# A change to a kernel

A Trainium2 kernel in raw Bass. Each change is traced through the code before it is run; then its result is given, and at the end why.

## The inputs

From the reference program:

~~~python
kernel_name = 'mk_vit_tower_cls_d2_tok_img1024_r4_85823e'
~~~

The reference program's inputs, by name, type and shape:

~~~text
x: float32 [8, 256, 64, 2]
cls_tok: float32 [1, 1, 256]
L0_tok_log_dt: float32 [256]
L0_tok_inv_A_real: float32 [256, 64]
L0_tok_A_imag: float32 [256, 64]
L0_tok_B_ri: float32 [256, 64, 2]
L0_attn_W_qkv: float32 [256, 768]
L0_attn_b_qkv: float32 [768]
L0_attn_W_proj: float32 [256, 256]
L0_attn_b_proj: float32 [256]
L0_ffn_Wr: float32 [256, 8]
L0_ffn_W1: float32 [8, 256, 384]
L0_ffn_W2: float32 [8, 384, 256]
L0_ffn_W3: float32 [8, 256, 384]
L1_attn_in_proj_w: float32 [768, 256]
L1_attn_in_proj_b: float32 [768]
L1_attn_out_proj_w: float32 [256, 256]
L1_attn_out_proj_b: float32 [256]
L1_attn_Qp_w: float32 [64, 256]
L1_attn_Qp_b: float32 [64]
L1_attn_Kp_w: float32 [64, 256]
L1_attn_Kp_b: float32 [64]
L1_attn_Vp_w: float32 [256, 256]
L1_attn_Vp_b: float32 [256]
L1_attn_lam: float32 []
L1_attn_ff1_w: float32 [1024, 256]
L1_attn_ff1_b: float32 [1024]
L1_attn_ff2_w: float32 [256, 1024]
L1_attn_ff2_b: float32 [256]
L1_attn_ln1_g: float32 [256]
L1_attn_ln1_b: float32 [256]
L1_attn_ln2_g: float32 [256]
L1_attn_ln2_b: float32 [256]
L1_ffn_w_gate: float32 [704, 256]
L1_ffn_w_up: float32 [704, 256]
L1_ffn_w_down: float32 [256, 704]
~~~

## The kernel

This version passes the check below. Parts that the changes do not touch are left out, as marked.

~~~python
import math
from contextlib import ExitStack
import concourse.bass as bass
from concourse import mybir
ALU = mybir.AluOpType
ACT = mybir.ActivationFunctionType
AX = mybir.AxisListType
F32 = mybir.dt.float32
I32 = mybir.dt.int32
U32 = mybir.dt.uint32
ds = bass.ds
P = 128
# ... lines 13 to 15 left out
NST = 64
TOK = HID + 1
# ... lines 18 to 21 left out
class Steps:
    def __init__(self, eng, sem, per_unit=0):
        self.eng, self.sem, self.per = eng, sem, per_unit
        self.base, self.before, self.n = 0, 0, 0
    def begin(self):
        self.before, self.n = self.base + self.n, 0
    def unit(self, u):
        self.base, self.n = self.before + u * self.per, 0
    def end(self):
        assert self.n == self.per, (self.sem, self.n, self.per)
    def after(self, units):
        self.base, self.n = self.before + units * self.per, 0
    def __call__(self, ins):
        ins.then_inc(self.sem, 1)
        self.n += 1
        return self.base + self.n
    def wait(self):
        self.eng.wait_ge(self.sem, self.base + self.n)
# ... lines 40 to 78 left out
def tokenizer(nc, mem, io, loads, sem, sb, pb):
# ... lines 80 to 108 left out
    (loaded, x_in, vst, pst, chain, g_re, g_im, g_sb, g_ps, w16, powers16, powers_v, powers_p, powers_a, u_re, u_im,
     u_act, q_block, k_ps, k_sb, t_ps, t_sb, begun, cls_in, fetched, eye, emptied) = (sem("tk_" + n) for n in (
# ... lines 111 to 122 left out
    with nc.Block() as block:
        @block.sync
        def _(sp):
# ... lines 126 to 135 left out
            for dst, src in loads:
                sp.dma_start(dst, src).then_inc(fetched, 16)
# ... lines 138 to 179 left out
        def _(pool):
# ... lines 181 to 187 left out
            nc.gpsimd.affine_select(out=mem["eye8"][:, :, :], in_=mem["eye8"][:, :, :], compare_op=ALU.not_equal,
                                    fill=1.0, base=0, pattern=[[1, BATCH], [-1, BATCH]], channel_multiplier=0
# ... lines 190 to 214 left out
            for m, j in ((1, 1), (2, 2), (4, 3)):
# ... lines 216 to 218 left out
                for q, (u, v, op) in enumerate(((wr, wi, ALU.subtract), (wi, wr, ALU.add))):
# ... lines 220 to 239 left out
            def block_im(k, p, first):
                s.unit(k)
                if not first:
# ... lines 243 to 260 left out
        def _(dve):
# ... lines 262 to 334 left out
            def block_re(k, p, first):
                s.unit(k)
                if not first:
# ... lines 338 to 359 left out
        def _(pe):
            def products(k, p, first):
# ... lines 362 to 364 left out
                if not first:
# ... lines 366 to 369 left out
                for i in range(HB // 2):
                    for r in range(2):
                        for j in range(2):
                            for q in range(2):
                                rows = slice(q * NST, (q + 1) * NST)
                                outs = slice((2 * j + q) * NB, (2 * j + q + 1) * NB)
                                last = nc.tensor.matmul(ps[outs, p, i * n:(i + 1) * n],
                                                        QB[rows, p, r, j * HB // 2 + i, :],
                                                        U[rows, p, r, j * HB // 2 + i, :],
# ... lines 379 to 416 left out
        src, r, b = src[:, t, :], rstd[:, t:t + 1], nmr[:, t:t + 1]
    else:
        src, r, b = src[:, ds(t, 1), :], rstd[:, ds(t, 1)], nmr[:, ds(t, 1)]
    return nc.scalar.activation(out, src, ACT.Identity, bias=b, scale=r)
# ... lines 421 to 423 left out
        src, m, r = h[:, t, :], mv[:, t, 0:1], rstd[:, t:t + 1]
    else:
        src, m, r = h[:, ds(t, 1), :], mv[:, ds(t, 1), 0], rstd[:, ds(t, 1)]
# ... lines 427 to 445 left out
def banded_attention(nc, mem, w, loads, sem, sb, pb):
# ... lines 447 to 457 left out
    S = sb("ba_s", [P, 2, 2, TOK])
# ... lines 459 to 480 left out
    z = {n: sem("ba_" + n) for n in names}
    FIRST, REST = (slice(0, 2), slice(CLS, TILES)), (slice(2, CLS),)
    with nc.Block() as block:
        @block.sync
        def _(sp):
            for dst, src in loads:
                sp.dma_start(dst, src).then_inc(z["fetched"], 16)
# ... lines 488 to 525 left out
        def _(act):
# ... lines 527 to 552 left out
            def body(u, p, first, more):
# ... lines 554 to 556 left out
                if not first:
# ... lines 558 to 560 left out
                if not first:
# ... lines 562 to 590 left out
        def _(dve):
# ... lines 592 to 638 left out
            def body(u, p, first, more):
                s.base, s.n = s.before + (0 if first else (BAND + FINISH) * u - FINISH), 0
# ... lines 641 to 644 left out
                if not first:
# ... lines 646 to 651 left out
                if not first:
                    add(u - 1, 1 - p)
                assert s.n == BAND + (0 if first else FINISH)
# ... lines 655 to 663 left out
            s.base, s.n = s.before + (BAND + FINISH) * BATCH - FINISH, 0
# ... lines 665 to 693 left out
        def _(pe):
# ... lines 695 to 796 left out
            def body(u, p, first, more):
# ... lines 798 to 801 left out
                if not first:
                    turn_probs(u - 1, 1 - p)
                turn(u + 1)
                if not first:
# ... lines 806 to 808 left out
                if not first:
                    turn_out(u - 1)
                values(u + 1, 1 - p)
                if not first:
# ... lines 813 to 849 left out
def split_product(nc, out, lhs, rhs, start, stop):
    for i, (a, b) in enumerate(((0, 0), (0, 1), (1, 0))):
# ... lines 852 to 856 left out
NT = (2 * BATCH * TOK + NE * (P - 1)) // P
# ... lines 858 to 862 left out
def routed_experts(nc, mem, w, d, loads, sem, sb, pb):
    h, ident = mem["h"], mem["ident"]
    LOW, TAKEN = -3.0e38, -3.2e38
# ... lines 866 to 869 left out
    top = sb("ex_top", [P, TILES, 8])
    rep = sb("ex_rep", [P, TILES, 8])
# ... lines 872 to 876 left out
    before = sb("ex_before", [P, P])
# ... lines 878 to 888 left out
    base = sb("ex_base", [P, NE])
# ... lines 890 to 925 left out
    z = {n: sem("ex_" + n, n in ("scattered", "scattered_first")) for n in names}
    x_in = [sem("ex_x_in%d" % b) for b in range(XBUFS)]
    y_out = [sem("ex_y_out%d" % b) for b in range(3)]
    def rows_of(t):
        return BATCH if t == CLS else P
    with nc.Block() as block:
        @block.sync
        def _(sp):
            for dst, src in loads:
                sp.dma_start(dst, src).then_inc(z["fetched"], 16)
            sp.wait_ge(z["owned"], 1)
            rows = [None] * NT
            def load(t):
                if t == FULL:
                    sp.wait_ge(z["owned"], 2)
                rows[t] = nc.sync.value_load(row_i[0:1, t:t + 1], min_val=0, max_val=(ROW_TILES - 1) * P)
# ... lines 942 to 947 left out
                sp.dma_start(xin[:, t % XBUFS, :], x_rows[ds(rows[t], P), :]).then_inc(x_in[t % XBUFS], 16)
# ... lines 949 to 959 left out
        def _(pool):
# ... lines 961 to 966 left out
            s(g.affine_select(out=before[:, :], in_=before[:, :], compare_op=ALU.is_ge, fill=0.0, base=-1,
                              pattern=[[1, P]], channel_multiplier=-1))
            s(g.affine_select(out=valid[:, CLS:TILES], in_=valid[:, CLS:TILES], compare_op=ALU.is_ge, fill=0.0,
                              base=BATCH - 1, pattern=[[0, 1]], channel_multiplier=-1))
            s(g.iota(nth[:, :], [[1, NT]], base=0, channel_multiplier=0, allow_small_or_imprecise_dtypes=True))
            s(g.iota(base[:, :], [[REGION * P, NE]], base=1, channel_multiplier=0, allow_small_or_imprecise_dtypes=True))
            s(g.iota(region[:, :], [[REGION, NE]], base=0, channel_multiplier=0, allow_small_or_imprecise_dtypes=True))
# ... lines 974 to 1023 left out
        def _(dve):
# ... lines 1025 to 1027 left out
            s(nc.vector.memset(rep[:, :, 2:8], LOW))
# ... lines 1029 to 1035 left out
            def choose(g):
# ... lines 1037 to 1041 left out
                for t in range(lo, hi):
                    s(nc.vector.max(out=top[:, t, :], in_=lg[:, t, :]))
                s.wait()
                s(nc.vector.tensor_copy(rep[:, lo:hi, 0:2], top[:, lo:hi, 0:2]))
                s.wait()
                for t in range(lo, hi):
                    s(nc.vector.match_replace(out=lr[:, t, :], in_to_replace=rep[:, t, :], in_values=lg[:, t, :],
                                              imm_value=TAKEN))
# ... lines 1050 to 1058 left out
            def place_rows(g):
                lo, hi = GROUPS[g]
                dve.wait_ge(z["rank_ps"], g + 1)
                s(tt(place[:, lo:hi, :], rank[:, lo:hi, :], bc(base[:, :], 1, hi - lo), ALU.add))
# ... lines 1063 to 1138 left out
            def differences():
                s(tt(wt[:, :, :], lg[:, :, 0:NE], top[:, :, 0:1].broadcast_to([P, TILES, NE]), ALU.subtract))
                s.wait()
                dve.sem_inc(z["d_ready"], 1)
            def packing():
                s(stt(delta[:, :], cum[:, 0:NE], float(P), base[:, :], ALU.mult, ALU.subtract))
                s(stt(jump[:, :], ahead[:, :], -float(FULL), cum[:, 0:NE], ALU.add, ALU.add))
                s(stt(limit[:, :], used[:, :], float(P), base[:, :], ALU.mult, ALU.add))
# ... lines 1147 to 1237 left out
        def _(pe):
            mm = nc.tensor.matmul
            def turn(u):
# ... lines 1241 to 1243 left out
                rows, tiles = (BATCH, 1) if u == BATCH else (P, 2)
                for t in range(tiles):
                    for k in range(KC):
                        last = nc.tensor.transpose(ps[:, XB + u % 2, k * 2 * P + t * P:k * 2 * P + t * P + rows],
                                                   xn[0:rows, 2 * u + t, k * P:(k + 1) * P],
                                                   ident[0:rows, 0:rows])
                last.then_inc(z["x_ps"], 1)
            def gate(u):
                pe.wait_ge(z["xs_ready"], u + 1)
                g = next(g for g, (lo, hi) in enumerate(GROUPS) if lo <= 2 * u < hi)
# ... lines 1254 to 1330 left out
def fused_attention(nc, mem, w, d, loads, sem, sb, pb):
    ident, zt, h = mem["ident"], mem["z"], mem["h"]
    pos_i, share, y_rows = mem["pos_i"], mem["share"], d["y_rows"]
    NH, DH, R, KEEP, FILL = 16, 16, 64, 51, 5
    ROUNDS = -(-KEEP // 8)
    LAST = KEEP - 8 * (ROUNDS - 1)
# ... lines 1337 to 1359 left out
    v = sb("fa_v", [P, 2, 2, NH, STRIP])
    v2 = sb("fa_v2", [P, 2, 2, SEQ])
    vc8 = sb("fa_vc8", [BATCH, 2 * SEQ])
    vcb = sb("fa_vcb", [NH, 2, SEQ])
    v2c = sb("fa_v2c", [P, 2, SEQ])
    vblk = sb("fa_vblk", [P, 2, NH, STRIP])
    nm = sb("fa_nm", [P, 2, NH])
    nms = sb("fa_nms", [P, 2, 2, 2, NH // 2])
    mT = sb("fa_mT", [NH, 2, SEQ])
    nmc = sb("fa_nmc", [NH, 1])
    pc = sb("fa_pc", [NH, TOK])
    pcT = sb("fa_pcT", [P, 2, 2, NH])
    eT = sb("fa_eT", [P, 8, 2 * SEQ])
    e0T = sb("fa_e0T", [P, 2, TOK])
    cx = sb("fa_cx", [P, 2, QUADS, TOKP])
    sm = sb("fa_sm", [P, 33])
    rs = sb("fa_rs", [P, 33])
    rsb = sb("fa_rsb", [P, QUADS, TOKP])
    ccT = sb("fa_ccT", [P, QUADS, BATCH])
    E2 = sb("fa_e2", [P, 2, W5])
    WK = sb("fa_wk", [P, 2, W5])
    s2row = sb("fa_s2row", [1, TOK])
    nm2 = sb("fa_nm2", [P, 2])
# ... lines 1383 to 1390 stand in the diff
    wT = sb("fa_wT", [P, 2, 2 * P])
    wTc = sb("fa_wTc", [P, 2 * P])
    wcm = sb("fa_wcm", [P, 2, BATCH, BATCH])
    d8 = sb("fa_d8", [BATCH, BATCH])
    sg = sb("fa_sg", [P, 2])
    sbo = sb("fa_sbo", [P, SEQ])
    dm = sb("fa_dm", [P, KC, NH])
    got = sb("fa_got", [P, 2, 2, SEQ])
    late = got[0:BATCH].rearrange("p t a n -> p (t a n)")
    E2c, WKc, s2c = late[:, 0:W5], late[:, W5:2 * W5], late[:, 2 * W5:2 * W5 + TOK]
    at = sb("fa_at", [P, 2, 2], U32)
    bs, av, dev = sb("fa_bs", [P, 2, 6]), sb("fa_av", [P, 2, 2]), sb("fa_dev", [P, 2, 2])
    v2all = qs[:, 0, 0:BATCH * 2 * SEQ].bitcast(F32).rearrange(
        "p (b c n) -> p b c n", b=BATCH, c=2)
    ps = pb("fa_ps", [P, 8, 512])
    SB, ST, CB, FB = 0, 4, 6, 7
    names = ("norm_ready", "pst", "vst", "vtop", "vfin", "ast", "sig_ready", "w_ready", "wo_ready", "sbo_ps", "sbo_ready", "const_ready",
             "xnc_ready", "xct_ps", "xct_sb", "vc_ps", "vc_ready", "vc_out", "vc_in", "v2c_in", "xn_ready", "zb_ready", "x_ps", "x_taken",
             "q_ps", "q_taken", "k_ps", "k_taken", "qh_ready", "kh_ready", "ql_ready", "kl_ready", "blk_ready", "vblk_ready",
             "q_out", "k_out", "q_in", "k_in", "q2_ps", "q2_taken", "v_ps", "va_taken", "v2_taken", "v2_out", "cq_ps", "mc_ready",
             "pc_ready", "s2row_ready", "s2row_out", "s_ps", "max_done", "nmh_ready", "nms_ready", "mt_ps", "mt_taken", "m_in", "pt_ps",
             "pt_taken", "s2_ps", "m2_ready", "e2_ready", "wk_done", "wk_ready", "wt_ps", "wt_taken", "wc_ps", "wc_taken", "ck_ps",
             "e0_ready", "st_ps", "e_ready", "quad_ps", "cx_taken", "sm_out", "sm_in", "rs_ready", "rs_out",
             "rsb_in", "cn_ready", "cc_ready", "proj_ps", "z_added", "fetched", "s2c_in", "m2c_ready", "e2c_ready", "wkc_ready",
# ... lines 1415 to 1421 stand in the diff
    HEADS_AT = {10: (0, 1), 11: (2, 3), 12: (4, 5), 13: (6, 7), 14: (8, 9), 15: (10, 11), 16: (12, 13), 17: (14, 15)}
    MAXES_AT = {11: (0, 1), 12: (2, 3), 13: (4, 5), 14: (6, 7), 15: (8, 9), 16: (10, 11), 17: (12, 13, 14, 15)}
    def bank(j):
        return SB + 2 * ((j + 1) % 2 if j < 10 else j % 2)
    def staged(eng, body):
        body(0, 0, True, True, True, True)
        with eng.Fori(0, 2) as i:
            body(2 * i + 1, 1, False, True, True, True)
            body(2 * i + 2, 0, False, True, True, True)
        for u in range(5, BATCH):
            body(u, u % 2, False, u + 1 < BATCH, u + 2 < BATCH, False)
    def slots(strips):
        return strips[:, :, 0:LONG].rearrange("r p (h n) -> r p h n", h=NH)
    def head(j, lo, n):
        return slice(j * TOK + lo, j * TOK + lo + n)
    def group(g):
        return slice(8 * g, 8 * g + 8)
    with nc.Block() as block:
        @block.sync
        def _(sp):
            def class_row(u):
                return d["fa_vc"][u:u + 1, :] if isinstance(u, int) else d["fa_vc"][ds(u, 1), :]
            def class_values(u, p):
# ... lines 1445 to 1455 left out
            def strips_out(u, p, part, a, ready, out, read):
# ... lines 1457 to 1459 left out
                src, dst = (qhl, khl)[part], d["fa_qk"][part, p, a]
                for c in range(KC):
                    sp.dma_start(dst[:, 8 * c:8 * c + 8, :].rearrange("d h n -> h d n"), src[:, a, c, :]).then_inc(z[out], 16)
# ... lines 1463 to 1485 left out
            def values_out(u, p):
                sp.wait_ge(z["v2_taken"], 2 * u + 2)
                dst = d["fa_v2"][u] if isinstance(u, int) else d["fa_v2"][ds(u, 1)].rearrange("o p c n -> (o p) c n")
                sp.dma_start(dst, v2[:, p]).then_inc(z["v2_out"], 16)
# ... lines 1490 to 1542 left out
            for dst, src in loads:
                sp.dma_start(dst, src).then_inc(z["fetched"], 16)
# ... lines 1545 to 1562 left out
        def _(pool):
# ... lines 1564 to 1571 left out
            def routed_rows(u):
# ... lines 1573 to 1576 left out
                pool.sem_inc(z["pool_go"], 1)
# ... lines 1578 to 1580 left out
            def deviations(u):
# ... lines 1582 to 1585 left out
                pool.sem_inc(z["pool_go"], 1)
# ... lines 1587 to 1592 left out
                pool.sem_inc(z["pool_go"], 1)
# ... lines 1594 to 1610 left out
            step(g.tensor_scalar(w["o"][:, :, :], w["o"][:, :, :], sg[:, 0:1], None, ALU.mult))
# ... lines 1612 to 1614 left out
            step(g.affine_select(out=dm[:, :, :], in_=dm[:, :, :], compare_op=ALU.is_ge, fill=0.0, base=0,
                                 pattern=[[128, KC], [-16, NH]], channel_multiplier=1))
            step(g.affine_select(out=dm[:, :, :], in_=dm[:, :, :], compare_op=ALU.is_ge, fill=0.0, base=15,
                                 pattern=[[-128, KC], [16, NH]], channel_multiplier=-1))
            def base(u):
# ... lines 1620 to 1623 left out
                pool.wait_ge(z["qh_ready"], u + 1)
                g.tensor_tensor(qhl[:, 1], qf[:, p], qhl[:, 0], ALU.subtract).then_inc(z["ql_ready"], 1)
                pool.wait_ge(z["kh_ready"], u + 1)
                g.tensor_tensor(khl[:, 1], kf[:, :, :], khl[:, 0], ALU.subtract).then_inc(z["kl_ready"], 1)
            def class_blocks(u, p):
                if not isinstance(u, int) or u:
                    pool.wait_ge(z["cq_ps"], u)
                    pool.wait_ge(z["ck_ps"], u)
                pool.wait_ge(z["q_taken"], KC * (u + 1))
                pool.wait_ge(z["k_taken"], KC * (u + 1))
                g.tensor_tensor(qblk[:, :, :], qf[:, p, :, 0:1].broadcast_to([P, KC, NH]), dm[:, :, :], ALU.mult
                                ).then_inc(z["blk_ready"], 1)
                g.tensor_tensor(kblk[:, :, :], kf[:, :, 0:1].broadcast_to([P, KC, NH]), dm[:, :, :], ALU.mult
                                ).then_inc(z["blk_ready"], 1)
            def class_values(u, p):
                pool.wait_ge(z["vc_in"], 16 * (u + 1))
                if not isinstance(u, int) or u >= 2:
                    pool.wait_ge(z["quad_ps"], QUADS * (u - 1))
                g.tensor_tensor(vblk[0:NH, p, :, 0:DH], vcb[:, p, :].rearrange("k (h d) -> k h d", h=NH),
                                bc(ident[0:NH, 0:NH], 2, DH), ALU.mult).then_inc(z["vblk_ready"], 1)
            def shared_context(u, p):
                pool.wait_ge(z["rsb_in"], 64 * (u + 1))
                g.tensor_tensor(cx[:, p, :, 0:TOK], cx[:, p, :, 0:TOK], rsb[:, :, 0:TOK], ALU.mult
# ... lines 1647 to 1657 stand in the diff
                                ).then_inc(z["nms_ready"], 1)
            def body(u, p, first, more, two, three):
                if more:
                    base(u + 1)
                    low_parts(u + 1, 1 - p)
# ... lines 1663 to 1672 stand in the diff
                    routed_rows(u + 3)
                if more:
                    low_maxima(u + 1, 0)
                    low_maxima(u + 1, 1)
            low_parts(0, 0)
            class_blocks(0, 0)
            pool.wait_ge(z["sbo_ready"], 1)
            base(0)
            pool.wait_ge(z["xnc_ready"], 1)
            step(g.memset(zt[:, CLS, :], 0.0))
            step(g.tensor_tensor(zt[0:BATCH, CLS, :], xnc[0:BATCH, :], sbo[0:BATCH, :], ALU.add))
            step(g.memset(vblk[:, :, :, :], 0.0))
            step(g.tensor_copy(vblk[0:NH, 0, :, DH], ident[0:NH, 0:NH]))
            step(g.tensor_copy(vblk[0:NH, 1, :, DH], ident[0:NH, 0:NH]))
            deviations(1)
            routed_rows(2)
            low_maxima(0, 0)
            low_maxima(0, 1)
            class_values(0, 0)
            staged(pool, body)
            shared_context(BATCH - 1, 1)
        @block.scalar
        def _(act):
            cp = nc.scalar.activation
            cp(sg[:, 1:2], w["lam"][:, :], ACT.Exp, scale=-1.0).then_inc(z["ast"], 1)
            act.wait_ge(z["normc_ready"], 1)
            normalised(nc, mem, h, CLS, xnc[:, :]).then_inc(z["xnc_ready"], 1)
            def rows(u):
# ... lines 1701 to 1752 left out
                cp(e0T[0:NH, p, SEQ:TOK], pc[:, 0:1], ACT.Copy).then_inc(z["e0_ready"], 1)
            def turned_class_probs(u, p):
                act.wait_ge(z["pt_ps"], u + 1)
                cp(pcT[:, p, :, :], ps[:, FB, 0:2 * NH].rearrange("p (c h) -> p c h", c=2), ACT.Copy
                   ).then_inc(z["pt_taken"], 1)
            def turned_maxima(u, k):
                act.wait_ge(z["mt_ps"], 2 * u + k + 1)
                if not isinstance(u, int) or u:
                    act.wait_ge(z["m_in"], 16 * (2 * u + k - 1))
                cp(mT[:, k, :], ps[0:NH, FB, 0:SEQ], ACT.Copy).then_inc(z["mt_taken"], 1)
            def class_keys(u, p):
                act.wait_ge(z["ck_ps"], u + 1)
                cp(e0T[0:NH, p, 0:SEQ], ps[0:NH, FB, 0:SEQ], ACT.Exp).then_inc(z["e0_ready"], 1)
            def probs(u, j):
                act.wait_ge(z["st_ps"], N * u + j + 1)
                if not (isinstance(u, int) and u == 0 and j < 8):
                    act.wait_ge(z["quad_ps"], QUADS * u + j // 4 - 1)
                cp(eT[:, j % 8, :], ps[:, ST + j % 2, :], ACT.Exp).then_inc(z["e_ready"], 1)
            def take_quad(u, p, c):
                act.wait_ge(z["quad_ps"], QUADS * u + c + 1)
                if c == 0 and (not isinstance(u, int) or u >= 2):
                    act.wait_ge(z["proj_ps"], u - 1)
                    act.wait_ge(z["cc_ready"], u - 1)
# ... lines 1776 to 1782 stand in the diff
                              accum_out=sums2[:, t:t + 1])
                last.then_inc(z["e2_ready"], 1)
            def class_row_probs():
                act.wait_ge(z["m2c_ready"], 1)
                cp(E2c[:, 0:TOK], s2c[:, :], ACT.Exp, bias=nm2c[:, 0:1], accum_out=sums2c[:, 0:1]
                   ).then_inc(z["e2c_ready"], 1)
            def turned_weights(u):
                act.wait_ge(z["wt_ps"], u + 1)
                if not isinstance(u, int) or u:
                    act.wait_ge(z["proj_ps"], u)
                cp(wT[:, :, :], ps[:, FB, :].rearrange("p (c q) -> p c q", c=2), ACT.Copy).then_inc(z["wt_taken"], 1)
            def turned_class_weights(u):
                act.wait_ge(z["wc_ps"], u + 1)
                cp(wTc[0:1, :], ps[0:1, FB, 0:2 * P], ACT.Copy).then_inc(z["wc_taken"], 1)
            def body(u, p, first, more, two, three):
                probs(u, 0)
                if more:
                    queries(u + 1, 1 - p)
                    keys(u + 1)
                probs(u, 1)
                turned_maxima(u, 1)
                probs(u, 2)
# ... lines 1805 to 1835 left out
                if two:
                    rows(u + 2)
# ... lines 1838 to 1842 left out
                if two:
                    turned_rows(u + 2)
            act.wait_ge(z["xct_ps"], 1)
            cp(xTc[:, :, :], ps[:, CB, 0:KC * BATCH].rearrange("p (k b) -> p k b", k=KC), ACT.Copy
               ).then_inc(z["xct_sb"], 1)
            rows(0)
            act.wait_ge(z["xct_sb"], 1)
            turned_rows(0)
            act.wait_ge(z["w_ready"], 1)
            queries(0, 0)
            keys(0)
            sparse_operands(0)
            values(0, 0, 0)
            values(0, 0, 1)
            act.wait_ge(z["const_ready"], 1)
            class_probs(0, 0)
            turned_class_probs(0, 0)
            rows(1)
            sparse_probs(0)
            turned_maxima(0, 0)
            turned_rows(1)
            staged(act, body)
        @block.vector
# ... lines 1866 to 1872 stand in the diff
            s(nc.vector.memset(k2[R:P, :], 0.0))
            s(nc.vector.memset(v2c[:, :, :], 0.0))
            s(nc.vector.memset(wTc[:, :], 0.0))
            s(nc.vector.memset(e0T[:, :, :], 0.0))
            s.wait()
            dve.sem_inc(z["const_ready"], 1)
            s(nc.vector.memset(ks[ROWS:P, :, :].bitcast(F32), 1.0))
            dve.wait_ge(z["ast"], 1)
            s(ts(sg[:, 0:1], sg[:, 1:2], 1.0, None, ALU.add))
            s.wait()
            s(nc.vector.reciprocal(sg[:, 0:1], sg[:, 0:1]))
            s.wait()
            s(ts(sg[:, 1:2], sg[:, 0:1], -1.0, 1.0, ALU.mult, ALU.add))
            s.wait()
            dve.sem_inc(z["sig_ready"], 1)
            def mix_class():
                rows = slice(0, BATCH)
                dve.wait_ge(z["got_c"], 32)
                for a in range(2):
                    s(stt(h[rows, CLS, :], xn[rows, a, :], share[rows, a, CLS:TILES], h[rows, CLS, :], ALU.mult, ALU.add))
                    s.wait()
                s(nc.vector.bn_stats(mem["bn"][:, CLS, :], h[:, CLS, :]))
                s.wait()
                nc.vector.bn_aggr(mem["mv"][:, CLS, :], mem["bn"][:, CLS, :]).then_inc(z["mixed"], 1)
            def mix(u, part):
# ... lines 1898 to 1900 left out
                elif part == 2:
# ... lines 1902 to 1904 left out
                    dve.sem_inc(z["dve_go"], 1)
                    for t in range(2):
                        mx(nc.vector.bn_stats(bs[:, t, :], h[:, ds(2 * u + t, 1), :]))
                    return
                mx.wait()
                if part == 3:
                    dve.sem_inc(z["dve_go"], 1)
                    for t in range(2):
                        last = nc.vector.bn_aggr(av[:, t, :], bs[:, t, :])
                    last.then_inc(z["mixed"], 1)
                    mx.end()
                    return
                for t in range(2):
                    tile = ds(2 * u + t, 1)
                    mx(stt(h[:, tile, :], got[:, t, part, :].unsqueeze(1), share[:, part, tile], h[:, tile, :], ALU.mult,
                           ALU.add))
            def mix_all(u):
                for part in range(4):
                    mix(u, part)
            mx = Steps(dve, z["vcomb"], 6)
            mix_class()
            mix_all(0)
            s(nc.vector.memset(v[:, :, :, :, DH:STRIP], 0.0))
            s(nc.vector.memset(qs[ROWS:P, :, :].bitcast(F32), 0.0))
            s.wait()
            s(nc.vector.memset(v[:, :, :, :, DH:DH + 1], 1.0))
# ... lines 1931 to 1937 stand in the diff
                    dve.wait_ge(z["q_out"], 64 * u)
                dve.wait_ge(z["q_taken"], KC * (u + 1))
                high_part(nc.vector, qhl[:, 0], qf[:, p]).then_inc(z["qh_ready"], 1)
            def high_keys(u):
                if not isinstance(u, int) or u:
                    dve.wait_ge(z["k_out"], 64 * u)
                dve.wait_ge(z["k_taken"], KC * (u + 1))
                high_part(nc.vector, khl[:, 0], kf[:, :, :]).then_inc(z["kh_ready"], 1)
            def values(u, p, t):
                if t == 0 and (not isinstance(u, int) or u >= 2):
                    dve.wait_ge(z["proj_ps"], u - 1)
                    dve.wait_ge(z["v2_out"], 16 * (u - 1))
                dve.wait_ge(z["va_taken"], 2 * u + t + 1)
                tt(v2[:, p, t, :], ps[:, FB, SEQ:2 * SEQ], w["bv2"][:, :], ALU.add).then_inc(z["v2_taken"], 1)
            def class_max(u):
                if not isinstance(u, int) or u:
                    dve.wait_ge(z["pc_ready"], u)
                dve.wait_ge(z["cq_ps"], u + 1)
                nc.vector.tensor_reduce(nmc[:, :], ps[0:NH, SB, 0:TOK], AX.X, ALU.max, negate=True
                                        ).then_inc(z["mc_ready"], 1)
            def head_max(u, j):
                if j == 0 and (not isinstance(u, int) or u):
                    dve.wait_ge(z["ck_ps"], u)
                    dve.wait_ge(z["nms_ready"], 2 * u)
                dve.wait_ge(z["s_ps"], N * u + j + 1)
                b = bank(j)
                nc.vector.tensor_reduce(nm[:, :, j], ps[:, b:b + 2, 0:TOK], AX.X, ALU.max, negate=True
                                        ).then_inc(z["max_done"], 1)
            def high_maxima(u, k):
                if not isinstance(u, int) or u:
                    dve.wait_ge(z["mt_ps"], 2 * u + k - 1)
                dve.wait_ge(z["max_done"], N * u + 8 * k + 8)
                high_part(nc.vector, nms[:, :, k, 0], nm[:, :, group(k)]).then_inc(z["nmh_ready"], 1)
            def sparse_max(u):
                dve.wait_ge(z["s2_ps"], u + 1)
                if not isinstance(u, int) or u:
# ... lines 1974 to 1991 stand in the diff
                s(nc.vector.tensor_reduce(keptv, dst, AX.X, ALU.add))
                s.wait()
                s(stt(keptv, total, 1e-9, keptv, ALU.mult, ALU.add))
                s.wait()
                s(nc.vector.reciprocal(keptv, keptv))
# ... lines 1997 to 2011 stand in the diff
                if not isinstance(u, int) or u:
                    dve.wait_ge(z["rs_out"], 16 * u)
                nc.vector.reciprocal(rs[:, :], sm[:, :]).then_inc(z["rs_ready"], 1)
            def add_attention(u):
                dve.wait_ge(z["proj_ps"], u + 1)
                dve.wait_ge(z["zb_ready"], u + 1)
                tt(zt[:, ds(2 * u, 2), :], zt[:, ds(2 * u, 2), :], ps[:, FB, :].rearrange("p (t d) -> p t d", t=2),
                   ALU.add).then_inc(z["z_added"], 1)
            def statistics(u):
                dve.wait_ge(z["z_added"], u + 1)
                for t in range(2):
                    nc.vector.bn_stats(mem["bn"][:, ds(2 * u + t, 1), :], zt[:, ds(2 * u + t, 1), :]
                                       ).then_inc(z["vfin"], 1)
            def class_row_max():
                s(nc.vector.memset(E2c[:, TOK:W5], -1.0))
                dve.wait_ge(z["s2c_in"], 16)
                s(nc.vector.tensor_reduce(nm2c[:, :], s2c[:, :], AX.X, ALU.max, negate=True))
                s.wait()
                dve.sem_inc(z["m2c_ready"], 1)
            def class_row_weights():
# ... lines 2032 to 2038 stand in the diff
                dve.sem_inc(z["wkc_ready"], 1)
                s(ts(d8[:, :], ident[B8, B8], WKc[:, 0:1], None, ALU.mult))
                dve.wait_ge(z["wct_ps"], 1)
                for c in range(2):
                    s(tt(wcm[:, c], bc(ps[:, SB, c * BATCH:(c + 1) * BATCH], 1, BATCH), mem["eye8"][:, :, :], ALU.mult))
                s.wait()
# ... lines 2045 to 2051 stand in the diff
                    if sl == 1 and more:
                        high_queries(u + 1, 1 - p)
                    if sl == 1 and two:
                        mix(u + 2, 1)
                    if sl == 1 and more:
                        high_keys(u + 1)
                    if sl in (5, 6) and two:
                        mix(u + 2, sl - 3)
                    if sl == 6 and not first:
                        add_attention(u - 1)
                    if sl == 7 and not first:
                        statistics(u - 1)
                    if sl == 8 and more:
                        class_max(u + 1)
                    elif sl == 8:
                        class_row_max()
                    if sl in (8, 9) and more:
                        values(u + 1, 1 - p, sl - 8)
                    if more:
                        for j in MAXES_AT.get(sl, ()):
                            head_max(u + 1, j)
                            if j % 8 == 7:
                                high_maxima(u + 1, j // 8)
# ... lines 2075 to 2084 stand in the diff
                st.end()
            high_queries(0, 0)
            high_keys(0)
            mix_all(1)
            dve.wait_ge(z["sbo_ps"], 1)
            s(stt(sbo[:, :], w["bo"][:, :], sg[:, 0:1], ps[:, ST + 1, 0:SEQ], ALU.mult, ALU.add))
            s.wait()
            dve.sem_inc(z["sbo_ready"], 1)
            dve.wait_ge(z["vc_ps"], 1)
            nc.vector.tensor_copy(vc8[:, 0:SEQ], ps[0:BATCH, ST, 0:SEQ]).then_inc(z["vc_ready"], 1)
            tt(vc8[:, SEQ:2 * SEQ], ps[0:BATCH, ST, SEQ:2 * SEQ], w["bv2"][0:BATCH, :], ALU.add
               ).then_inc(z["vc_ready"], 1)
            values(0, 0, 0)
            values(0, 0, 1)
            class_max(0)
            for j in range(N):
                head_max(0, j)
                if j % 8 == 7:
                    high_maxima(0, j // 8)
                if j == 9:
                    sparse_max(0)
            staged(dve, body)
            dve.wait_ge(z["vfin"], 2 * BATCH - 2)
# ... lines 2108 to 2118 left out
        def _(pe):
# ... lines 2120 to 2251 left out
            def turn_weights(u, more):
                pe.wait_ge(z["wk_ready"], 2 * u + 2)
# ... lines 2254 to 2257 left out
                for c in range(2):
                    for t in range(2):
                        last = nc.tensor.transpose(ps[:, FB, (c * 2 + t) * P:(c * 2 + t + 1) * P],
                                                   WK[:, t, 1 + c * P:1 + (c + 1) * P], ident[:, :])
                last.then_inc(z["wt_ps"], 1)
            def turn_class_weights(u):
                pe.wait_ge(z["wt_taken"], u + 1)
                for t in range(2):
                    last = nc.tensor.transpose(ps[0:1, FB, t * P:(t + 1) * P], WK[:, t, 0:1], ident[:, :])
                last.then_inc(z["wc_ps"], 1)
            def project(u, p, done=False):
# ... lines 2269 to 2275 left out
                for t in range(2):
                    dst, cols = ps[:, FB, t * SEQ:(t + 1) * SEQ], slice(t * P, (t + 1) * P)
                    for k in range(2):
                        mm(dst, wT[:, k, cols], v2[:, p, k, :], start=(k == 0), stop=False)
                    mm(dst, wTc[:, cols], v2c[:, p, :], start=False, stop=False)
                    if done and t == 0:
                        pe.wait_ge(z["cn_ready"], u + 1)
                    for c in range(QUADS):
                        last = mm(dst, cx[:, p, c, cols], w["o"][:, c, :], start=False, stop=(c == QUADS - 1))
                last.then_inc(z["proj_ps"], 1)
            def class_rows():
                pe.wait_ge(z["wkc_ready"], 1)
                for c in range(2):
                    last = nc.tensor.transpose(ps[:, SB, c * BATCH:(c + 1) * BATCH], WKc[:, 1 + c * P:1 + (c + 1) * P],
# ... lines 2290 to 2297 left out
            def body(u, p, first, more, two, three):
                for sl in range(SLOTS):
# ... lines 2300 to 2312 left out
                    if sl == 5 and not first:
# ... lines 2314 to 2370 left out
def feed_forward(nc, mem, w, weights, own, loads, sem, sb, pb):
# ... lines 2372 to 2378 left out
    st = sb("ff_st", [P, 2, 6])
# ... lines 2380 to 2389 left out
    names = ("norm_ready", "xn_ready", "x_ps", "xt_ready", "xb_ready", "hid_ps", "hid_ready", "y_ps", "ag_ready",
             "dev_ready", "hb_ready", "h_done", "vst", "pst", "y_read", "fetched", "own_in", "columns_in", "f1_in", "f2_in", "w_scaled", "w_rounded", "dve_go", "pool_go")
    z = {n: sem("ff_" + n) for n in names}
# ... lines 2393 to 2400 left out
    with nc.Block() as block:
        @block.sync
        def _(sp):
            sp.dma_start(*own[-1]).then_inc(z["columns_in"], 16)
            for name, (dst, src) in zip(("f1_in", "f2_in"), weights):
                sp.dma_start(dst, src).then_inc(z[name], 16)
            for dst, src in own[:-1]:
                sp.dma_start(dst, src).then_inc(z["own_in"], 16)
            for dst, src in loads:
                sp.dma_start(dst, src).then_inc(z["fetched"], 16)
# ... lines 2411 to 2413 left out
        def _(pool):
# ... lines 2415 to 2435 left out
            def body(u, p):
                s.base, s.n = s.before + 3 * u + ROUNDED * parts_before(u), 0
# ... lines 2438 to 2444 left out
                pool.sem_inc(z["pool_go"], 1)
# ... lines 2446 to 2464 left out
        def _(act):
# ... lines 2466 to 2481 left out
            def body(u, p, first, more):
# ... lines 2483 to 2498 left out
        def _(dve):
# ... lines 2500 to 2511 left out
            def sums(u, p):
# ... lines 2513 to 2518 left out
                s(nc.vector.bn_stats(st[:, p, :], y))
                s.wait()
                dve.sem_inc(z["dve_go"], 1)
                s(nc.vector.bn_aggr(ag[:, p, :], st[:, p, :]))
                s.wait()
                dve.sem_inc(z["ag_ready"], 1)
            def body(u, p, first, more):
                s.base = s.before + (0 if first else u * 6 - 3)
                if not first:
                    s.base += SCALED * parts_before(u)
                s.n = 0
                if has_part(u):
                    dve.wait_ge(z["fetched"], 16 * len(loads))
                    if not first:
# ... lines 2533 to 2536 left out
                if not first:
# ... lines 2538 to 2541 left out
            s.base, s.n = s.before + 6 * TILES - 3 + SCALED * PARTS, 0
# ... lines 2543 to 2546 left out
        def _(pe):
# ... lines 2548 to 2566 left out
            def body(u, p, first, more):
# ... lines 2568 to 2589 left out
    s(nc.vector.tensor_reduce(sc, src, AX.X, ALU.max, apply_absolute_value=True))
# ... lines 2591 to 2611 left out
def quantised_ffn(nc, mem, w, out, sem, sb, pb):
# ... lines 2613 to 2639 left out
    names = ("norm_ready", "xn_ready", "vst", "pst", "wt_ps", "wt_act", "wt_dve", "xg_ready", "xq_ready", "x_ps",
             "xt_ready", "gate_ps", "up_ps", "sl_ready", "hid_done", "hg_ready", "hq_ready", "ht_ps", "ht_ready",
             "y_ps", "h_done", "stored", "pool_go", "dve_go")
    z = {n: sem("qf_" + n) for n in names}
# ... lines 2644 to 2666 left out
        src = bank.rearrange("p (c r) -> p c r", c=2)
# ... lines 2668 to 2670 left out
    with nc.Block() as block:
# ... lines 2672 to 2681 left out
        def _(pool):
# ... lines 2683 to 2688 left out
            def rows(u, p):
# ... lines 2690 to 2694 left out
            def body(u, p):
                s.base, s.n = s.before + 2 * ROUNDED * u - ROUNDED * without_rows(u), 0
                if more(u, 2):
                    rows(u + 2, p)
# ... lines 2699 to 2703 left out
            rows(0, 0)
            rows(1, 1)
# ... lines 2706 to 2708 left out
        def _(act):
# ... lines 2710 to 2718 left out
            for j in range(9):
                if j % 2 == 0:
                    act.wait_ge(z["wt_ps"], j + 1)
                    for dst, src in turned_weights(j):
                        last = cp(dst, src, ACT.Copy)
                    last.then_inc(z["wt_act"], 1)
            def rows(u):
# ... lines 2726 to 2739 left out
            def body(u, p):
# ... lines 2741 to 2747 left out
                if more(u):
                    rows(u + 1)
                if more(u, 3):
                    centred(u + 3, 1 - p)
            rows(0)
# ... lines 2753 to 2757 left out
        def _(dve):
            tt, ts = nc.vector.tensor_tensor, nc.vector.tensor_scalar
            s = Steps(dve, z["vst"])
            for j in range(9):
                if j % 2:
                    dve.wait_ge(z["wt_ps"], j + 1)
                    for dst, src in turned_weights(j):
                        last = nc.vector.tensor_copy(dst, src)
                    last.then_inc(z["wt_dve"], 1)
            def grid(src, t, m, top, sc, iv):
                s(nc.vector.tensor_reduce(top, src, AX.X, ALU.max, apply_absolute_value=True))
                s.wait()
                s(ts(sc, top, 1.0 / 6.0, 1e-12, ALU.mult, ALU.max))
# ... lines 2771 to 2779 left out
            def rows(u, p):
# ... lines 2781 to 2790 left out
            def body(u, p):
                s.base, s.n = s.before + (STEPS * u - 2 if started(u, 2) else (STEPS - 1) * u), 0
                s.base -= GRID * without_rows(u)
                if more(u, 2):
                    dve.wait_ge(z["xq_ready"], u + 1)
                    rows(u + 2, p)
# ... lines 2797 to 2808 left out
            rows(0, 0)
            rows(1, 1)
            s.begin()
            tiles(dve, body)
            s.base, s.n = s.before + STEPS * TILES - 2 - 2 * GRID, 0
# ... lines 2814 to 2816 left out
        def _(pe):
# ... lines 2818 to 2821 left out
            for j in range(9):
                if j >= 7:
                    pe.wait_ge(z["wt_dve" if j % 2 == 0 else "wt_act"], 1)
                for a in range(2):
                    for b in range(2):
                        dst = ps[:, 1 + j % 7, (a * 2 + b) * P:(a * 2 + b + 1) * P]
                        if j < 6:
                            src = gu[:, j // 3, 2 * (j % 3) + b, a * P:(a + 1) * P]
                        else:
# ... lines 2831 to 2833 left out
                            dst = dst[0:n]
                        last = nc.tensor.transpose(dst, src, ident[:, :])
# ... lines 2836 to 2885 left out
def vision_tower(nc, d, out):
    with ExitStack() as top:
        stages = []
        def stage(build, *args):
            ctx, mine = ExitStack(), []
            def sem(name, lasting=False):
                mine.append((top if lasting else ctx).enter_context(nc.semaphore(name)))
                return mine[-1]
            mem["spent"] = stages[-1][0] if stages else []
            with ExitStack() as space:
                build(nc, mem, *args, sem, *allocators(space))
# ... lines 2897 to 2902 left out
        keep, _ = allocators(top)
        mem = {"h": keep("h", [P, TILES, SEQ]), "ident": keep("ident", [P, P]),
               "mv": keep("mv", [P, TILES, 2]), "bn": keep("bn", [P, TILES, 6]),
               "rstd": keep("rstd", [P, TILES]), "mhalf": keep("mhalf", [P, TILES]),
               "eye8": keep("eye8", [P, BATCH, BATCH]), "nmr": keep("nmr", [P, TILES]),
               "pos_i": keep("pos_i", [P, 2, TILES], U32), "share": keep("share", [P, 2, TILES])}
        wf = {"qk": keep("wf_qk", [P, KC, 2 * SEQ]), "qk2": keep("wf_qk2", [P, KC, P]),
              "v": keep("wf_v", [P, KC, 2 * SEQ]), "o": keep("wf_o", [P, 4, SEQ]),
              "bqk": keep("wf_bqk", [P, 2 * KC]), "bq2": keep("wf_bq2", [64, 2]), "bv2": keep("wf_bv2", [P, SEQ]),
              "bvs": keep("wf_bvs", [P, 4]),
              "bo": keep("wf_bo", [P, SEQ]), "lam": keep("wf_lam", [P, 1])}
# ... lines 2914 to 2922 left out
        with ExitStack() as first:
            early, _ = allocators(first)
# ... lines 2925 to 2933 left out
            with ExitStack() as held:
# ... lines 2935 to 2937 left out
                for e in range(NE):
                    for j, n in enumerate(("W1", "W3", "W2")):
# ... lines 2940 to 3027 left out
~~~

## The check

Each version is built for the chip and then run in the instruction-level simulator with its race detector on. The run must end, and the outputs must be finite and agree with the reference within bounds. A version can fail by a data race, a semaphore race, a deadlock, NaN or inf, wrong values, a read of memory that it has not written, or a refusal by the build. The simulator fills memory that was never written with NaN and refuses most reads of bytes that still belong to an earlier tile.

## Change 1, to the kernel above

~~~diff
--- before.py
+++ after.py
@@ -1383,8 +1383,8 @@
     nm2c = sb("fa_nm2c", [BATCH, 1])
     sums2 = sb("fa_sums2", [P, 2])
     sums2c = sb("fa_sums2c", [BATCH, 1])
-    top = sb("fa_top", [P, 8])
-    rep = sb("fa_rep", [P, 8])
+    top = sb("fa_top", [P, 2, 8])
+    rep = sb("fa_rep", [P, 2, 8])
     kept = sb("fa_kept", [P, 2])
     r2 = sb("fa_r2", [P, 2])
     r2c = sb("fa_r2c", [BATCH, 1])
@@ -1415,7 +1415,7 @@
              "wct_ps", "wcm_ready", "v2_in", "yc_ps", "dve_go", "pool_go", "pe_go",
              "at_ready", "got_c", "got_in", "vcomb", "mixed", "pnorm", "normc_ready")
     z = {n: sem("fa_" + n, n in ("got_c", "got_in")) for n in names}
-    ROUNDS_AT = {0: 2, 2: 2, 3: 2, 4: 2, 5: 2, 6: 1, 7: 2, 8: 1}
+    ROUNDS_AT = {0: 1, 2: 1, 3: 1, 4: 1, 5: 1, 7: 1, 8: 1}
     SLOTS = 18
     TURNED_AT = {0: (0,), 1: (1,), 2: (2, 3), 3: (4,), 4: (5,), 5: (6,), 6: (7, 8), 7: (9,), 8: (10,), 9: (11,), 10: (12,),
                  11: (13,), 12: (14,), 13: (15,)}
@@ -1647,11 +1647,12 @@
                                 ).then_inc(z["cn_ready"], 1)
                 pool.wait_ge(z["cn_ready"], u + 1)
                 g.tensor_copy(ccT[:, :, ds(u, 1)], cx[:, p, :, SEQ:TOK]).then_inc(z["cc_ready"], 1)
-            def share_weights(u, t):
-                pool.wait_ge(z["wk_done"], 2 * u + t + 1)
-                pool.sem_inc(z["pool_go"], 1)
-                g.tensor_scalar(WK[:, t, 0:TOK], WK[:, t, 0:TOK], r2[:, t:t + 1], None, ALU.mult
-                                ).then_inc(z["wk_ready"], 1)
+            def share_weights(u):
+                pool.wait_ge(z["wk_done"], u + 1)
+                for t in range(2):
+                    pool.sem_inc(z["pool_go"], 1)
+                    g.tensor_scalar(WK[:, t, 0:TOK], WK[:, t, 0:TOK], r2[:, t:t + 1], None, ALU.mult
+                                    ).then_inc(z["wk_ready"], 1)
             def low_maxima(u, k):
                 pool.wait_ge(z["nmh_ready"], 2 * u + k + 1)
                 g.tensor_tensor(nms[:, :, k, 1], nm[:, :, group(k)], nms[:, :, k, 0], ALU.subtract
@@ -1663,10 +1664,9 @@
                     class_blocks(u + 1, 1 - p)
                 if not first:
                     shared_context(u - 1, 1 - p)
-                share_weights(u, 0)
                 if more:
                     class_values(u + 1, 1 - p)
-                share_weights(u, 1)
+                share_weights(u)
                 if two:
                     deviations(u + 2)
                 if three:
@@ -1776,7 +1776,7 @@
                 cp(cx[:, p, c, 0:TOK], ps[:, CB, 0:TOK], ACT.Copy).then_inc(z["cx_taken"], 1)
             def sparse_probs(u):
                 if not isinstance(u, int) or u:
-                    act.wait_ge(z["wk_done"], 2 * u)
+                    act.wait_ge(z["wk_done"], u)
                 act.wait_ge(z["m2_ready"], u + 1)
                 for t in range(2):
                     last = cp(E2[:, t, 0:TOK], ps[:, SB + 2 + t, 0:TOK], ACT.Exp, bias=nm2[:, t:t + 1],
@@ -1866,7 +1866,7 @@
         def _(dve):
             tt, ts, stt = nc.vector.tensor_tensor, nc.vector.tensor_scalar, nc.vector.scalar_tensor_tensor
             s = Steps(dve, z["vst"])
-            s(nc.vector.memset(rep[:, LAST:8], -1.0))
+            s(nc.vector.memset(rep[:, :, LAST:8], -1.0))
             s(nc.vector.memset(E2[:, :, TOK:W5], -1.0))
             s(nc.vector.memset(cx[:, :, :, TOK:TOKP], 1.0))
             s(nc.vector.memset(q2[R:P, :], 0.0))
@@ -1931,7 +1931,7 @@
             s(nc.vector.memset(ks[0:ROWS, :, LONG:LONG + 1].bitcast(F32), 0.0))
             s.wait()
             dve.sem_inc(z["const_ready"], 1)
-            TOP_STEPS = 2 * (2 * ROUNDS + 1) + 2 * 5
+            TOP_STEPS = 2 * (2 * ROUNDS + 1) + 5
             st = Steps(dve, z["vtop"], TOP_STEPS)
             def high_queries(u, p):
                 if not isinstance(u, int) or u:
@@ -1974,18 +1974,21 @@
                     dve.wait_ge(z["e2_ready"], u)
                 nc.vector.tensor_reduce(nm2[:, :], ps[:, SB + 2:SB + 4, 0:TOK], AX.X, ALU.max, negate=True
                                         ).then_inc(z["m2_ready"], 1)
-            def keep_round(s, r, src, dst, tp, rp):
-                dve.sem_inc(z["dve_go"], 1)
-                s(nc.vector.max(out=tp, in_=src if r == 0 else dst))
-                s.wait()
+            def keep_round(s, r, rows):
+                for src, dst, tp, rp in rows:
+                    dve.sem_inc(z["dve_go"], 1)
+                    found = s(nc.vector.max(out=tp, in_=src if r == 0 else dst))
+                first = found - len(rows)
                 if r == ROUNDS - 1:
-                    s(nc.vector.tensor_copy(rp[:, 0:LAST], tp[:, 0:LAST]))
-                    s.wait()
-                    tp = rp
-                dve.sem_inc(z["dve_go"], 1)
-                s(nc.vector.match_replace(out=dst, in_to_replace=tp, in_values=src if r == 0 else dst,
-                                          imm_value=-2.0))
-                s.wait()
+                    for i, (src, dst, tp, rp) in enumerate(rows):
+                        dve.wait_ge(s.sem, first + i + 1)
+                        found = s(nc.vector.tensor_copy(rp[:, 0:LAST], tp[:, 0:LAST]))
+                    first = found - len(rows)
+                for i, (src, dst, tp, rp) in enumerate(rows):
+                    dve.sem_inc(z["dve_go"], 1)
+                    dve.wait_ge(s.sem, first + i + 1)
+                    s(nc.vector.match_replace(out=dst, in_to_replace=rp if r == ROUNDS - 1 else tp,
+                                              in_values=src if r == 0 else dst, imm_value=-2.0))
             def kept_weights(s, src, dst, total, keptv, rv, om):
                 s(stt(dst, dst, -1.5, src, ALU.is_lt, ALU.mult))
                 s.wait()
@@ -1997,15 +2000,17 @@
                 s.wait()
                 s(ts(rv, keptv, om, None, ALU.mult))
                 s.wait()
-            def keep(u, t, r):
-                if t == 0 and r == 0:
+            def keep(u, r):
+                if r == 0:
                     dve.wait_ge(z["e2_ready"], u + 1)
                     if not isinstance(u, int) or u:
                         dve.wait_ge(z["wc_ps"], u)
-                keep_round(st, r, E2[:, t, :], WK[:, t, :], top[:, :], rep[:, :])
-            def keep_weights(u, t):
-                kept_weights(st, E2[:, t, 0:TOK], WK[:, t, 0:TOK], sums2[:, t:t + 1], kept[:, t:t + 1], r2[:, t:t + 1],
-                             sg[:, 1:2])
+                else:
+                    dve.wait_ge(st.sem, st.base + st.n - 1)
+                keep_round(st, r, [(E2[:, t, :], WK[:, t, :], top[:, t, :], rep[:, t, :]) for t in range(2)])
+            def keep_weights(u):
+                st.wait()
+                kept_weights(st, E2[:, :, 0:TOK], WK[:, :, 0:TOK], sums2[:, :], kept[:, :], r2[:, :], sg[:, 1:2])
                 dve.sem_inc(z["wk_done"], 1)
             def shares(u):
                 dve.wait_ge(z["sm_in"], 16 * (u + 1))
@@ -2032,7 +2037,9 @@
                 dve.wait_ge(z["e2c_ready"], 1)
                 B8 = slice(0, BATCH)
                 for r in range(ROUNDS):
-                    keep_round(s, r, E2c[:, :], WKc[:, :], top[B8, :], rep[B8, :])
+                    s.wait()
+                    keep_round(s, r, [(E2c[:, :], WKc[:, :], top[B8, 0, :], rep[B8, 0, :])])
+                s.wait()
                 kept_weights(s, E2c[:, 0:TOK], WKc[:, 0:TOK], sums2c[:, 0:1], kept[B8, 0:1], r2c[:, 0:1], sg[B8, 1:2])
                 s(ts(WKc[:, 0:TOK], WKc[:, 0:TOK], r2c[:, 0:1], None, ALU.mult))
                 s.wait()
@@ -2045,7 +2052,7 @@
                 dve.sem_inc(z["wcm_ready"], 1)
             def body(u, p, first, more, two, three):
                 st.unit(u)
-                rounds = iter([(t, r) for t in range(2) for r in range(ROUNDS)])
+                rounds = iter(range(ROUNDS))
                 for sl in range(SLOTS):
                     if sl == 1 and two:
                         mix(u + 2, 0)
@@ -2075,10 +2082,10 @@
                             if j == 9:
                                 sparse_max(u + 1)
                     for _ in range(ROUNDS_AT.get(sl, 0)):
-                        t, r = next(rounds)
-                        keep(u, t, r)
+                        r = next(rounds)
+                        keep(u, r)
                         if r == ROUNDS - 1:
-                            keep_weights(u, t)
+                            keep_weights(u)
                 if not more:
                     class_row_weights()
                 shares(u)
~~~

### Trace

1. Hunks in order.
- `fa_top` and `fa_rep` become `[P, 2, 8]`, 64 bytes per partition instead of 32.
- `ROUNDS_AT` now places single rounds at slots 0, 2, 3, 4, 5, 7 and 8.
- Pool `share_weights(u)` handles both tiles after one `wk_done` wait. It now stands after `class_values`.
- Scalar `sparse_probs` waits `wk_done` for `u` instead of `2 * u`.
- The memset of `rep` covers both rows, and `TOP_STEPS` changes.
- `keep_round` takes a list of rows and uses per-row waits. `keep` and `keep_weights` cover both tiles of `E2`, `WK`, `top`, `rep`, `sums2`, `kept` and `r2`.
- The class path calls `keep_round` with one row and its own `s.wait()`.
- `body` iterates over `range(ROUNDS)`.

2. Space and counts. Growth is 64 bytes per partition over both tiles; the total cannot be formed from the printed lines, and the growth is tiny. `KEEP` is 51, so `ROUNDS = 7` and `LAST = 3`. `ROUNDS_AT` sums to 7, so `next(rounds)` yields 0 to 6 and `keep_weights(u)` runs in slot 8. Steps per unit: seven rounds of two `max` and two `match_replace` make 28, two copies in round 6 make 30, and five in `kept_weights` make 35. `2 * (2 * 7 + 1) + 5` is 35, so `st.end()` holds.

3. Does any consumer of `wk_done` still expect two per unit? `dve.sem_inc(z["wk_done"], 1)` now runs once per unit. Pool waits `u + 1`, giving 1, 2, up to `BATCH`. Scalar `sparse_probs(u)` waits `u`, which says unit `u-1` has finished reading `E2`; for unit 0 it is skipped. PE waits `wk_ready` for `2 * u + 2`, and Pool still increments that twice per unit. All printed counts match.

4. Could moving `share_weights` after `class_values` close a cycle? `class_values(u + 1, 1 - p)` waits `vc_in` for `16 * (u + 2)` and, from unit 2, `quad_ps` for `QUADS * u`, which belongs to units before `u`. Neither printed count needs `wk_ready` of unit `u`. The second tile's share already stood after it. Vector still finishes its selection in slot 8. No cycle appears in the printed lines; the left-out PE slots are not judged.

5. Are `r2` and `WK` overwritten while Pool still reads them? At round 0, `dve.wait_ge(z["wc_ps"], u)` stands before the first `max`. `wc_ps` follows `turn_class_weights`, and before it `turn_weights`, which waits both `wk_ready` increments of that unit. The chain closes this reuse.

6. Operand shapes in `kept_weights`. `E2[:, :, 0:TOK]` and `WK[:, :, 0:TOK]` are both `[P, 2, TOK]`. `tensor_reduce` over `AX.X` gives `[P, 2]`, matching `kept[:, :]`, `sums2[:, :]` and `r2[:, :]`. `sg[:, 1:2]` is one scalar per partition. The arithmetic per tile is unchanged. `st.wait()` precedes it and covers both final `match_replace` calls.

7. `keep_round`, round 0 of unit 0, with `st.base = 0`. `max` of row 0 makes the count 1 and `max` of row 1 makes it 2, so `found = 2` and `first = 0`. Row 0's `match_replace` waits `first + i + 1 = 1`, and row 1's waits 2. Each reads its own `top` row after the matching `max` is complete. The calls write `WK[:, 0, :]` at count 3 and `WK[:, 1, :]` at count 4. Within the round every dependence has its wait.

8. Round 1, in slot 2. `keep` runs `dve.wait_ge(st.sem, st.base + st.n - 1)`, which is 3. That proves row 0's `match_replace` complete, so `max` of row 0 may read `WK[:, 0, :]`. Then, with no further wait on `st.sem`, the loop issues `nc.vector.max(out=tp, in_=src if r == 0 else dst)` for row 1, reading `WK[:, 1, :]`. Its writer is the `match_replace` that increments to 4. Which line awaits 4? `dve.sem_inc(z["dve_go"], 1)` is an increment and waits for nothing. The next wait on `st.sem` is `first + i + 1` in the match loop, where `first = 4`, so it asks for 5; it stands after both `max` calls. Nothing printed waits for 4 before the read.

9. Does in-order Vector issue close it? The Trainium skill's VectorE page says a same-engine read after a write is not made safe by the pipeline drain, and that the compiler wants a semaphore there. It also reports that one intervening Vector op removed the stale read in its measurement. Here `max` of row 0 does intervene, so silicon might return right values. That is a measurement, not an ordering. A detector that asks for a semaphore path finds none from count 4 to this read.

10. Could other work in between supply the order? Between rounds at slots 2, 3 and 4 the printed body has no other work (`MAXES_AT` starts at slot 11 and `mix` is at 1, 5 and 6), so those rounds follow each other directly. For a middle round 3, the count before it is 12. The wait asks for 11, while the row 1 writer is 12. In round 6 the wait in `keep` likewise asks for 23 against 24, but there other work stands before the round in slot 8. The same gap also leaves `max` of row 1 writing `top[:, 1, :]` while the earlier `match_replace` of row 1 reads it as `in_to_replace`.

11. Round 6 and the class path. The copies wait for each `max`; then `first = found - 2` counts the copies, and each `match_replace` waits for its own copy of `rep`. `rep` elements 3 to 7 come from the memset, complete at the first `s.wait()`. The class path passes one row and calls `s.wait()` in full before each round, so it has no such gap. `top[B8, 0, :]` was last used by unit rounds finished under `st.wait()`.

12. Weighing. Counts, cross-engine handshakes and shapes close. One gap remains: from round 1 of unit 0, row 1's `max` reads `WK[:, 1, :]` with only row 0's write awaited. It is met on every schedule, early in the first unit. The doubt is whether the intervening `max` counts as ordering; the code's own per-row waits in the match loop, with the same spacing, suggest it does not. The forecast is a data race.

Verdict before the run: it fails with a data race (chance of passing: 30 in 100).

### Result

The version failed with a data race.

~~~text
RaceCondition: Single-core race (core 0)
READ(fa_wk) without proper synchronization with prior op WRITE(fa_wk) which is DVE instruction #679, but this READ is only synchronized with DVE instructions through #678.
Prior Instruction I-8940 : DVE MatchReplace wait:S[fa_vtop]>=6 out=[dt.float32@fa_wk_set+262:[[524, 128], [1, 262]]] in=[dt.float32@fa_top_set+8:[[16, 128], [1, 8]], dt.float32@fa_wk_set+262:[[524, 128], [1, 262]]] imm_value=-2.0  update:S[fa_vtop]++1
Current Instruction I-8945 : DVE Max out=[dt.float32@fa_top_set+8:[[16, 128], [1, 8]]] in=[dt.float32@fa_wk_set+262:[[524, 128], [1, 262]]]  update:S[fa_vtop]++1
~~~

## Trying a fix

Step 8 found this fault: row 1's `Max` (I-8945) reads `fa_wk_set+262`, written by row 1's `MatchReplace` (I-8940, DVE #679), with sync only through #678. The writer's wait for 6 places it in round 1, count 8; round 2 awaits 7. Each row needs its own wait, supplied inside `keep_round`.

~~~diff
--- before.py
+++ after.py
@@ -1976,5 +1976,8 @@
                                         ).then_inc(z["m2_ready"], 1)
             def keep_round(s, r, rows):
-                for src, dst, tp, rp in rows:
+                done = s.base + s.n - len(rows)
+                for i, (src, dst, tp, rp) in enumerate(rows):
+                    if r:
+                        dve.wait_ge(s.sem, done + i + 1)
                     dve.sem_inc(z["dve_go"], 1)
                     found = s(nc.vector.max(out=tp, in_=src if r == 0 else dst))
@@ -2006,6 +2009,4 @@
                     if not isinstance(u, int) or u:
                         dve.wait_ge(z["wc_ps"], u)
-                else:
-                    dve.wait_ge(st.sem, st.base + st.n - 1)
                 keep_round(st, r, [(E2[:, t, :], WK[:, t, :], top[:, t, :], rep[:, t, :]) for t in range(2)])
             def keep_weights(u):
~~~

In round 2 of unit 0 the `max` of row 0 now waits for 7 and that of row 1 for 8, which covers both the read of `WK` and the overwrite of `top`. Waits add no steps, so `TOP_STEPS` stays 35, and each awaited increment is already issued. The class path only repeats its `s.wait()`. What remains is a hidden fault in left-out lines, or the extra runtime wait values inside the `Fori` body. Chance of passing: 87 in 100.

The patched version passed the check.

The pass confirms that a wait for each row's own last step cures the race. It does not separate the two hunks, and the patched version was not run on a chip. The rows stay interleaved and nothing of the change is given up. Row 0's wait keeps its value. In the class path, from its second round on, the new wait repeats the `s.wait()` before it, which is redundant but adds no order.

## Why change 1 failed

The rule comes from the message: a read needs a wait or an explicit drain that reaches its writer, also on one engine. Before the change, the `s.wait()` calls in `keep_round` stood after every step.

The Trainium skill's VectorE page says the drain alone does not make a same-engine read safe, but measured one intervening Vector op as removing the stale read. Row 0's `max` intervenes, so a chip would probably be unharmed; this pair was not run on one.

The trace in hindsight. The forecast was right. Step 8 decided it: one wait, for row 0's writer, serves both `max` calls. But it put the fault one round early. Step 8's "Nothing printed waits for 4 before the read" does not hold in unit 0: slot 1 runs `mix(u + 2, 1)`, whose `mx.wait()` likely awaits Vector steps issued after count 4, which protects round 1 there; lines of `mix` are left out. Step 9, "finds none from count 4 to this read", and step 12, "from round 1 of unit 0", fall with it: the race reported is in round 2. Step 10's direct succession of slots 2, 3 and 4 agrees with that. The result settles step 12's doubt: an intervening `max` is no ordering for the checker. Step 10's reuse of `top[:, 1, :]` has the same gap, which the patched version's wait closes too.

To carry over. When two rows are interleaved on one engine, check that before each row's read some wait reaches that row's own last writer or a later step of the engine, since a single wait of count minus one covers only the first row. Also look for other waits on that engine between the rounds before naming the round that fails.
